# A change to a kernel

A Trainium2 kernel in raw Bass. Each change is traced through the code before it is run; then its result is given, and at the end why.

## The inputs

From the reference program:

~~~python
kernel_name = 'mk_perceiver_d4_seqx_r8_f6c637'
~~~

The reference program's inputs, by name, type and shape:

~~~text
x: float32 [16, 32, 256]
ctx_512: float32 [16, 512, 64]
L0_xattn_Wq: float32 [2048, 256]
L0_xattn_w_kc_q: float32 [16, 128, 192]
L0_xattn_w_kc_kv: float32 [16, 128, 64]
L0_xattn_W_qr: float32 [16, 192, 64]
L0_xattn_W_kr: float32 [16, 64, 64]
L0_xattn_Wo: float32 [256, 2048]
L0_attn_Wq: float32 [256, 256]
L0_attn_bq: float32 [256]
L0_attn_Wk: float32 [256, 256]
L0_attn_bk: float32 [256]
L0_attn_Wv: float32 [256, 256]
L0_attn_bv: float32 [256]
L0_attn_Wo: float32 [256, 256]
L0_attn_bo: float32 [256]
L0_ffn_gate_w: float32 [8, 256]
L0_ffn_w_gate: float32 [8, 256, 176]
L0_ffn_w_up: float32 [8, 256, 176]
L0_ffn_w_down: float32 [8, 176, 256]
L0_ffn_shgate_w: float32 [256]
L0_ffn_shw_gate: float32 [256, 352]
L0_ffn_shw_up: float32 [256, 352]
L0_ffn_shw_down: float32 [352, 256]
L1_xattn_Wq: float32 [256, 256]
L1_xattn_Wkv_expand: float32 [512, 64]
L1_xattn_Wout: float32 [256, 256]
L1_attn_wq: float32 [256, 2048]
L1_attn_bq: float32 [2048]
L1_attn_wk: float32 [256, 512]
L1_attn_bk: float32 [512]
L1_attn_wv: float32 [256, 512]
L1_attn_bv: float32 [512]
L1_attn_wo: float32 [2048, 256]
L1_attn_bo: float32 [256]
L1_ffn_wq_gate: int32 [704, 256]
L1_ffn_s_gate: float32 [704]
L1_ffn_wq_up: int32 [704, 256]
L1_ffn_s_up: float32 [704]
L1_ffn_wq_down: int32 [256, 704]
L1_ffn_s_down: float32 [256]
L2_xattn_Wq: float32 [2048, 256]
L2_xattn_w_kc_q: float32 [16, 128, 192]
L2_xattn_w_kc_kv: float32 [16, 128, 64]
L2_xattn_W_qr: float32 [16, 192, 64]
L2_xattn_W_kr: float32 [16, 64, 64]
L2_xattn_Wo: float32 [256, 2048]
L2_attn_Wq: float32 [256, 256]
L2_attn_Wk: float32 [256, 16]
L2_attn_Wv: float32 [256, 16]
L2_attn_Wo: float32 [256, 256]
L2_attn_bo: float32 [256]
L2_ffn_w1: float32 [704, 256]
L2_ffn_w2: float32 [256, 704]
L2_ffn_w3: float32 [704, 256]
L3_xattn_Wq: float32 [2048, 256]
L3_xattn_w_kc_q: float32 [16, 128, 192]
L3_xattn_w_kc_kv: float32 [16, 128, 64]
L3_xattn_W_qr: float32 [16, 192, 64]
L3_xattn_W_kr: float32 [16, 64, 64]
L3_xattn_Wo: float32 [256, 2048]
L3_attn_in_proj_w: float32 [1288, 256]
L3_attn_conv_w: float32 [768, 4]
L3_attn_conv_b: float32 [768]
L3_attn_dt_bias: float32 [8]
L3_attn_A_log: float32 [8]
L3_attn_D_skip: float32 [8]
L3_attn_norm_w: float32 [512]
L3_attn_out_proj_w: float32 [256, 512]
L3_ffn_w1: float32 [1024, 256]
L3_ffn_w2: float32 [1024, 256]
L3_ffn_w3: float32 [256, 1024]
~~~

## The kernel

This version passes the check below. Parts that the changes do not touch are left out, as marked.

~~~python
from contextlib import ExitStack
import numpy as np
import concourse.bass as bass
from concourse import mybir
F32 = mybir.dt.float32
F32R = mybir.dt.float32r
BF16 = mybir.dt.bfloat16
I32 = mybir.dt.int32
U32 = mybir.dt.uint32
ALU = mybir.AluOpType
ACT = mybir.ActivationFunctionType
AX = mybir.AxisListType
P = 128
BATCH, SEQ, D = 16, 32, 256
TOK = BATCH * SEQ
NT = TOK // P
KD = D // P
# ... lines 18 to 33 left out
    def settle(self, engine):
        engine.wait_ge(self.sem, self.n)
class Core:
    def __init__(self, nc, ctx, dram):
# ... lines 38 to 42 left out
        self.xn_t = sb("xn_t", KD * TOK)[:, :].rearrange("p (k n) -> p k n", k=KD)
# ... lines 44 to 46 left out
        self.ctx_rows = sb("ctx_rows", BATCH * KT * DC)
# ... lines 48 to 50 left out
        self.q_area = sb("q_area", 8192)
# ... lines 52 to 59 left out
        self.bank = [ctx.enter_context(nc.psum_tensor(f"bank{i}", [P, 512], F32)) for i in range(8)]
# ... lines 61 to 82 left out
def cut(ap, at, *shape):
    n = int(np.prod(shape))
    v = ap[:, at:at + n]
    names = "abcde"[:len(shape)]
    if len(shape) == 1:
        return v
    return v.rearrange(f"p ({' '.join(names)}) -> p {' '.join(names)}", **dict(zip(names, shape)))
def start_stage(c):
    nc, d = c.nc, c.dram
    rows = cut(c.ctx_rows, 0, BATCH, KT, DC)
    parts = cut(c.layer_w, 0, BATCH, KT, 2, DC)
    table = cut(c.q_area, 0, 2, KT, DC)
# ... lines 95 to 102 left out
    with nc.Block() as block:
# ... lines 104 to 123 left out
        def _(pe):
# ... lines 125 to 153 left out
            for i in range(steps):
# ... lines 155 to 158 left out
                if 0 <= n < BATCH:
# ... lines 160 to 167 left out
        def _(dve):
            half = DC // 2
            c.arrived(dve, "table")
            for i in range(steps):
                if i < BATCH:
# ... lines 173 to 206 left out
        def _(act):
            for i in range(steps):
                h, n = i - 1, i - 6
                if 0 <= h < H:
# ... lines 211 to 213 left out
                    act.copy(a_sb[h % 2], c.bank[2 + h % 2][:, 0:DC]).then_inc(a_copied, 1)
                if 0 <= n < BATCH:
                    act.wait_ge(turned, n + 1)
                    act.copy(c.ctx_keys[:, n * LCTX:(n + 1) * LCTX], c.bank[6 + n % 2][:, :]).then_inc(copied, 1)
# ... lines 218 to 233 left out
def layer_norm(c):
    nc = c.nc
    eps_added, rstd_ready, normed, turned, copied = c.ln
# ... lines 237 to 240 left out
    rstd = c.small[:, 44:48]
    with nc.Block() as block:
        @block.vector
        def _(dve):
# ... lines 245 to 248 left out
            for t in range(NT):
                dve.tensor_scalar(c.xn[:, t], c.x_res[:, t], mean_var[:, t, 0:1], rstd[:, t:t + 1],
                                  ALU.subtract, ALU.mult).then_inc(normed, 1)
            for pair in range(2):
                dve.wait_ge(turned, 4 * i + 2 * pair + 1)
                dve.tensor_copy(c.xn_t[:, 0, pair * 256:(pair + 1) * 256], c.bank[2 * pair][:, 0:256]).then_inc(copied, 1)
        @block.gpsimd
        def _(pool):
# ... lines 257 to 259 left out
            pool.wait_ge(eps_added, i + 1)
            pool.tensor_tensor(rstd, var, c.small[:, 0:4], ALU.pow).then_inc(rstd_ready, 1)
        @block.scalar
        def _(act):
            for pair in range(2):
                act.wait_ge(turned, 4 * i + 2 * pair + 2)
                act.copy(c.xn_t[:, 1, pair * 256:(pair + 1) * 256], c.bank[2 * pair + 1][:, 0:256]).then_inc(copied, 1)
        @block.tensor
        def _(pe):
            for t in range(NT):
                pe.wait_ge(normed, NT * i + t + 1)
# ... lines 271 to 307 left out
def output_products(c, layer):
# ... lines 309 to 311 left out
    bank = c.bank[0][:, D:2 * D]
# ... lines 313 to 320 left out
    def copy(act, pr):
        act.wait_ge(u_made, pr + 1)
        act.copy(u_all[:, pr], bank).then_inc(u_copied, 1)
    return product, copy, u_copied
def queries_absorbed(c, layer, prefetch):
    nc = c.nc
    q_all = cut(c.q_area, 0, BATCH, H, SEQ)
# ... lines 328 to 331 left out
    with nc.Block() as block:
# ... lines 333 to 337 left out
        def _(pe):
            for pr in range(8):
# ... lines 340 to 342 left out
                for k in range(KD):
                    mm = pe.matmul(c.bank[6 + pr % 2][:, :], w_all[:, k, 2 * pr:2 * pr + 2].rearrange("p a d -> p (a d)"),
                                   c.xn_t[:, k], start=k == 0, stop=k == 1)
                mm.then_inc(q_made, 1)
                u_product(pe, pr)
        def copy_q(eng, copy, pr, odd):
            eng.wait_ge(q_made, pr + 1)
            src = c.bank[6 + pr % 2][DC * odd:DC * odd + DC, :].rearrange("p (b s) -> p b s", b=BATCH)
            for half in range(2):
                copy(q_all[DC * half:DC * half + DC, :, slot(2 * pr + odd)], src).then_inc(q_copied[odd], 1)
# ... lines 353 to 357 left out
        def _(act):
            for pr in range(8):
                copy_q(act, act.copy, pr, 1)
                u_copy(act, pr)
def queries_rotated(c, layer, prefetch):
    nc = c.nc
    q_all = cut(c.q_area, 0, BATCH, H, SEQ)
    qh_sb = [cut(c.work, TOK * i, TOK) for i in range(2)]
    rot = [cut(c.work, 1024 + 1024 * i, 2, TOK)[0:HQ] for i in range(2)]
    part = [cut(c.work, 3072 + TOK * i, BATCH, SEQ)[0:HQ] for i in range(2)]
    g_sb = [cut(c.work, 4096 + 256 * i, 2, 2, DC)[0:HQ] for i in range(4)]
    cos = [c.rope_q[:, s * SEQ:(s + 1) * SEQ].unsqueeze(1).to_broadcast([HQ, BATCH, SEQ]) for s in (0, 1)]
    sin = [c.rope_q[:, s * SEQ:(s + 1) * SEQ].unsqueeze(1).to_broadcast([HQ, BATCH, SEQ]) for s in (2, 3)]
# ... lines 371 to 376 left out
    with nc.Block() as block:
# ... lines 378 to 384 left out
        def _(pe):
            for i in range(H + 2):
                if i < H:
# ... lines 388 to 399 left out
                    for k in range(KD):
                        mm = pe.matmul(c.bank[1 + i % 2][:, :], wq[:, k], c.xn_t[:, k], start=k == 0, stop=k == 1)
# ... lines 402 to 424 left out
        def _(dve):
            for h in range(H):
# ... lines 427 to 431 left out
                lo, hi = (b[0:HQ, :].rearrange("p (b s) -> p b s", b=BATCH) for b in big(h))
                out = [rot[h % 2][:, s].rearrange("p (b s) -> p b s", b=BATCH) for s in range(2)]
# ... lines 434 to 439 left out
        def _(act):
            for i in range(H + 3):
                if i < H:
# ... lines 443 to 445 left out
                    for s in range(2):
                        act.copy(g_sb[i % 4][:, s], c.bank[0][0:HQ, s * DC:(s + 1) * DC].unsqueeze(1).to_broadcast([HQ, 2, DC])
# ... lines 448 to 451 left out
                    act.copy(qh_sb[i % 2], c.bank[1 + i % 2][:, :]).then_inc(qh_copied, 1)
                h = i - 3
                if h >= 0:
                    act.wait_ge(q_made, h + 1)
                    act.copy(q_all[:, :, slot(h)], c.bank[7][:, :].rearrange("p (b s) -> p b s", b=BATCH)).then_inc(q_copied, 1)
                if i < H and i % 2:
                    u_copy(act, i // 2)
def context_attention(c, layer, prefetch):
    nc = c.nc
    L = f"L{layer}"
    q_all = cut(c.q_area, 0, BATCH, TOK)
# ... lines 463 to 473 left out
    rows = cut(c.ctx_rows, 0, BATCH, KT, DC)
    units = 4 * BATCH
    scored, maxed, exped, turned, valued, inverted, normed, mixed_turned, mixed_copied, projected, added = (
        c.stage_sem(f"{L}_{n}") for n in ("scored", "maxed", "exped", "turned", "valued", "inverted",
                                    "normed", "mixed_turned", "mixed_copied", "projected", "added"))
    turned_copied = [c.stage_sem(f"{L}_turned_copied{i}") for i in range(2)]
    q_masked, q_lowed, q_highed = (c.stage_sem(f"{L}_{n}") for n in ("q_masked", "q_lowed", "q_highed"))
    with nc.Block() as block:
# ... lines 482 to 485 left out
        def _(pe):
# ... lines 487 to 504 left out
            def value(n):
                b, m = n // 4, n % 4
                pe.wait_ge(turned_copied[n % 2], n // 2 + 1)
                if m == 0 and b:
                    pe.wait_ge(normed, b)
# ... lines 510 to 513 left out
            def turn_mixed(b):
                pe.wait_ge(normed, b + 1)
# ... lines 516 to 521 left out
            def project(t):
                pe.wait_ge(mixed_copied, 4 * (t + 1))
                if t:
                    pe.wait_ge(added, t)
# ... lines 526 to 539 left out
        def add(dve, t):
            dve.wait_ge(projected, t + 1)
            dve.tensor_tensor(c.x_res[:, t], c.x_res[:, t], c.bank[7][:, 0:D], ALU.add).then_inc(added, 1)
            residual_added(c, dve, t, added, t + 1)
# ... lines 544 to 551 left out
        def _(dve):
            for b in range(2):
                mask_and_low(dve, b)
            for n in range(units + 10):
                if n % 4 == 0 and n and n // 4 + 1 < BATCH:
# ... lines 557 to 566 left out
                if n % 4 == 3 and n >= 7:
                    b = n // 4 - 1
                    if b < BATCH:
# ... lines 570 to 575 left out
                        dve.tensor_tensor(mixed[b % 2].rearrange("p h a d -> p (h a) d"),
                                          c.bank[5][:, 0:4 * DC].rearrange("p (m d) -> p m d", m=4),
                                          inv[:, 4 * b:4 * b + 4].unsqueeze(2).to_broadcast([P, 4, DC]), ALU.mult).then_inc(normed, 1)
                if n >= 25 and (n - 25) % 16 == 0:
                    add(dve, (n - 25) // 16)
        def high(act, b):
# ... lines 582 to 584 left out
            act.copy(q_high[:, b % 2], masked(b)).then_inc(q_highed, 1)
        @block.scalar
        def _(act):
            for b in range(2):
                high(act, b)
            for n in range(units + 10):
                if n % 4 == 1 and n > 1 and n // 4 + 1 < BATCH:
                    high(act, n // 4 + 1)
                m = n - 3
                if 0 <= m < units and m % 2:
# ... lines 595 to 597 left out
                    act.copy(probs_t[1].rearrange("p k n -> p (k n)"), c.bank[4][:, :]).then_inc(turned_copied[1], 1)
# ... lines 599 to 604 left out
                if n >= 9 and n % 4 == 2:
# ... lines 606 to 610 left out
                    act.copy(mixed_t[t % 2][:, :, SEQ * (b % 4):SEQ * (b % 4) + SEQ],
# ... lines 612 to 616 left out
def narrow_attention(c, L, w_q, w_kv, w_o, kind, prefetch, group, bias_qkv=None, bias_o=None, context_t=None):
# ... lines 618 to 623 left out
    k_spread = [cut(c.q_area, 4096 * half, 8, TOK) for half in range(2)]
# ... lines 625 to 631 left out
    names = ("bias_added", "projected", "q_rowed", "kv_rowed", "halved", "turned", "turned_copied", "spread", "spread_act", "scored", "shifted",
             "exped", "summed", "weighted", "p_turned", "valued", "gathered", "o_turned", "o_copied", "made", "added", "k_rotated", "q_rotated")
    s = {n: c.stage_sem(f"{L}_{n}") for n in names}
    one_head_kv = kind == "part"
    with nc.Block() as block:
# ... lines 637 to 640 left out
        def _(pe):
            def project(t):
# ... lines 643 to 647 left out
                for k in range(KD):
                    pe.matmul(bq[:, 0:D], c.xn_t[:, k, tok], w_q[:, k], start=k == 0, stop=k == 1)
                if context_t is not None:
                    mm = pe.matmul(bk[:, :], context_t[:, tok], w_kv, start=True, stop=True)
                else:
                    n = w_kv.shape[2]
                    for k in range(KD):
                        mm = pe.matmul(bk[:, 0:n], c.xn_t[:, k, tok], w_kv[:, k], start=k == 0, stop=k == 1)
# ... lines 656 to 683 left out
            def make(t):
                pe.wait_ge(s["o_copied"], t + 1)
                if t >= 2:
                    pe.wait_ge(s["added"], t - 1)
                for k in range(KD):
                    mm = pe.matmul(c.bank[2 + t % 2][:, 0:D], o_t[:, k, t * P:(t + 1) * P], w_o[:, k], start=k == 0, stop=k == 1)
                mm.then_inc(s["made"], 1)
# ... lines 691 to 697 left out
            for half in range(2):
                pe.wait_ge(s["spread"], 4 * (half + 1))
                pe.wait_ge(s["spread_act"], 4 * (half + 1))
                for b in range(BATCH):
# ... lines 702 to 713 left out
        def rotate(eng, count, x, at, done):
            n = half_rot
            x = x.rearrange("p (h d) -> p h d", h=H)
            part = [cut(c.q_area, at + 128 * i, H, n) for i in range(4)]
# ... lines 718 to 721 left out
            for i, (a, b) in enumerate(((lo, cos), (hi, sin), (lo, sin), (hi, cos))):
                count(eng.tensor_tensor(part[i], a, b, ALU.mult))
            count.settle(eng)
            eng.tensor_tensor(lo, part[0], part[1], ALU.subtract).then_inc(done, 1)
            eng.tensor_tensor(hi, part[2], part[3], ALU.add).then_inc(done, 1)
        @block.vector
        def _(dve):
            def rows(t):
                dve.wait_ge(s["projected"], t + 1)
                bq, bk = c.bank[t % 2], c.bank[2 + t % 2]
                if bias_qkv is not None:
                    dve.tensor_tensor(q_rows[:, t], bq[:, 0:D], bias_qkv[:, 0:D], ALU.add).then_inc(s["q_rowed"], 1)
                    for i, dst in enumerate((k_rows[:, t], v_rows[:, t])):
                        dve.tensor_tensor(dst, bk[:, i * D:(i + 1) * D], bias_qkv[:, (i + 1) * D:(i + 2) * D], ALU.add
                                          ).then_inc(s["kv_rowed"], 1)
                elif one_head_kv:
                    for i, dst in enumerate((k_rows[:, t], v_rows[:, t])):
                        src = bk[:, 16 * i:16 * i + 16].unsqueeze(1).to_broadcast([P, H, 16])
                        dve.tensor_copy(dst.rearrange("p (h d) -> p h d", h=H), src).then_inc(s["kv_rowed"], 1)
                else:
                    for i, dst in enumerate((k_rows[:, t], v_rows[:, t])):
# ... lines 743 to 771 left out
            def add(t):
                dve.wait_ge(s["made"], t + 1)
                dve.tensor_tensor(c.x_res[:, t], c.x_res[:, t], c.bank[2 + t % 2][:, 0:D], ALU.add).then_inc(s["added"], 1)
                residual_added(c, dve, t, s["added"], t + 1)
# ... lines 776 to 806 left out
        def _(act):
            if bias_qkv is None:
                for t in range(NT):
                    act.wait_ge(s["projected"], t + 1)
                    act.copy(q_rows[:, t], c.bank[t % 2][:, 0:D]).then_inc(s["q_rowed"], 1)
            for i, dst in ((1, q_t[:, 1]), (3, k_t[:, 1])):
                act.wait_ge(s["turned"], i + 1)
                act.copy(dst, c.bank[4 + i][:, :]).then_inc(s["turned_copied"], 1)
# ... lines 815 to 818 left out
            def gather(t):
                for j in range(4):
                    act.wait_ge(s["valued"], 4 * t + j + 1)
                    lo = SEQ * j
                    act.copy(o_rows[lo:lo + SEQ, t], c.bank[4 + j][lo:lo + SEQ, 0:D]).then_inc(s["gathered"], 1)
# ... lines 824 to 828 left out
def grouped_attention(c, prefetch):
# ... lines 830 to 835 left out
    q_t = [cut(area, at, BATCH, G, SEQ) for area, at in ((c.work, 0), (c.q_area, 2048))]
    k_t = [cut(c.work, at, TOK) for at in (2048, 5632)]
    v_rows = cut(c.work, 2560, NT, G * DH)
    probs = cut(c.work, 4608, BATCH, SEQ)
    probs_t = cut(c.work, 5120, NT, P)
    o_t = cut(c.q_area, 0, G, TOK)
    maxes, sums, inv = (cut(c.small, 64 + 64 * i, BATCH) for i in range(3))
    bias_q_scaled = c.small[:, 240:256]
    scale = DH ** -0.5
    names = ("v_made", "v_copied", "q_made", "q_copied", "k_made", "k_copied", "scored", "shifted", "exped", "weighted",
             "turned", "turned_copied", "valued", "gathered", "made", "added", "bias_scaled", "bias_added")
    s = {n: c.stage_sem(f"{L}_{n}") for n in names}
    scaled = c.stage_sem("L1f_weights_scaled")
    with nc.Block() as block:
# ... lines 850 to 853 left out
        def _(pe):
            def project(kv):
                if kv >= 2:
                    pe.wait_ge(s["turned_copied"], kv - 1)
                for k in range(KD):
                    mm = pe.matmul(c.bank[0][:, :], w_k[:, k, kv * DH:(kv + 1) * DH], c.xn_t[:, k], start=k == 0, stop=k == 1)
                mm.then_inc(s["k_made"], 1)
                if kv >= 3:
                    pe.wait_ge(s["added"], NT * (kv - 2))
                for g in range(G):
# ... lines 864 to 866 left out
                    for k in range(KD):
                        mm = pe.matmul(c.bank[1 + h % 2][:, :], w_q[:, k, h * DH:(h + 1) * DH], c.xn_t[:, k], start=k == 0, stop=k == 1)
                    mm.then_inc(s["q_made"], 1)
            def score(kv):
# ... lines 871 to 874 left out
                for b in range(BATCH):
# ... lines 876 to 895 left out
            def make(kv):
                pe.wait_ge(s["gathered"], 4 * (kv + 1))
                pe.wait_ge(s["q_copied"], G * min(kv + 3, G))
                if kv:
                    pe.wait_ge(s["added"], NT * kv)
                for t in range(NT):
                    if t >= 2:
                        pe.wait_ge(s["added"], NT * kv + t - 1)
# ... lines 904 to 906 left out
                    mm.then_inc(s["made"], 1)
            c.arrived(pe, "L1_attn")
            for t in range(NT):
                if t >= 2:
                    pe.wait_ge(s["v_copied"], t - 1)
                for k in range(KD):
                    mm = pe.matmul(c.bank[4 + t % 2][:, :], c.xn_t[:, k, t * P:(t + 1) * P], w_v[:, k], start=k == 0, stop=k == 1)
# ... lines 914 to 926 left out
        def _(dve):
# ... lines 928 to 932 left out
            def shift(kv):
# ... lines 934 to 936 left out
                src = c.bank[3][:, :].rearrange("p (b k) -> p b k", b=BATCH)
                c.v(dve.tensor_reduce(maxes, src, AX.X, ALU.max))
                c.v.settle(dve)
                dve.tensor_tensor(probs, src, maxes.unsqueeze(2).to_broadcast([P, BATCH, SEQ]), ALU.subtract).then_inc(s["shifted"], 1)
            def normalise(kv):
# ... lines 942 to 946 left out
                dve.tensor_tensor(probs, probs, inv.unsqueeze(2).to_broadcast([P, BATCH, SEQ]), ALU.mult).then_inc(s["weighted"], 1)
# ... lines 948 to 951 left out
            def add(kv):
                for t in range(NT):
                    dve.wait_ge(s["made"], NT * kv + t + 1)
                    if kv:
                        dve.wait_ge(s["added"], NT * (kv - 1) + t + 1)
                    dve.tensor_tensor(c.x_res[:, t], c.x_res[:, t], c.bank[1 + t % 2][:, 0:D], ALU.add).then_inc(s["added"], 1)
                    if kv == G - 1:
                        residual_added(c, dve, t, s["added"], NT * kv + t + 1)
# ... lines 960 to 977 left out
        def _(act):
            def copy_q(kv):
                if kv >= 2:
                    act.wait_ge(s["scored"], kv - 1)
                for g in range(G):
                    h = G * kv + g
                    act.wait_ge(s["q_made"], h + 1)
                    act.activation(q_t[kv % 2][:, :, g], c.bank[1 + h % 2][:, :].rearrange("p (b s) -> p b s", b=BATCH), ACT.Identity,
# ... lines 986 to 988 left out
            for kv in range(G):
# ... lines 990 to 993 left out
                for j in range(4):
                    act.wait_ge(s["valued"], 4 * kv + j + 1)
                    if kv:
                        act.wait_ge(s["made"], NT * kv)
                    act.copy(o_t.rearrange("p g (t b q) -> p t g b q", t=NT, b=4)[:, :, :, j],
                             c.bank[4 + j][:, :].rearrange("p (t g q) -> p t g q", t=NT, g=G)).then_inc(s["gathered"], 1)
HE = 176
HC = HE // 2
def gated_experts(c, L, experts, w_gate_up, w_down, weight_of, prepare):
    nc = c.nc
    silu = [cut(c.work, 256 * i, HE) for i in range(2)]
    hidden = [cut(c.work, 512 + 256 * i, 2, HC) for i in range(2)]
    hidden_t = [cut(c.work, 1024 + 256 * i, 2, P)[0:HC] for i in range(2)]
    names = ("made", "silued", "gated", "turned", "turned_copied", "downed", "summed", "added")
    s = {n: c.stage_sem(f"{L}_{n}") for n in names}
    units = NT * experts
    with nc.Block() as block:
# ... lines 1011 to 1017 left out
        def _(pe):
            prepare["tensor"](pe)
            def up(n):
# ... lines 1021 to 1023 left out
                for k in range(KD):
                    mm = pe.matmul(c.bank[n % 3][:, 0:2 * HE], c.xn_t[:, k, t * P:(t + 1) * P], w_gate_up(e, k),
                                   start=k == 0, stop=k == 1)
                mm.then_inc(s["made"], 1)
# ... lines 1028 to 1034 left out
            def down(n):
                t, e = divmod(n, experts)
                pe.wait_ge(s["turned_copied"], n + 1)
                if e == 0 and t >= 2:
                    pe.wait_ge(s["added"], t - 1)
# ... lines 1040 to 1051 left out
        def _(dve):
            prepare["vector"](dve)
            for n in range(units + 3):
                if n < units:
                    t, e = divmod(n, experts)
                    dve.wait_ge(s["silued"], n + 1)
# ... lines 1058 to 1062 left out
                    if weight is None:
                        dve.tensor_tensor(out, silu[n % 2], up, ALU.mult).then_inc(s["gated"], 1)
                    else:
                        dve.scalar_tensor_tensor(out, silu[n % 2], weight, up, ALU.mult, ALU.mult).then_inc(s["gated"], 1)
                if n >= 3 and (n - 3) % experts == experts - 1:
                    t = (n - 3) // experts
                    dve.wait_ge(s["downed"], (t + 1) * experts)
                    dve.tensor_tensor(c.x_res[:, t], c.x_res[:, t], c.bank[5 + t % 2][:, 0:D], ALU.add).then_inc(s["added"], 1)
                    residual_added(c, dve, t, s["added"], t + 1)
        @block.scalar
        def _(act):
            prepare["scalar"](act)
            for n in range(units + 2):
                if n < units:
                    act.wait_ge(s["made"], n + 1)
                    if n >= 2:
                        act.wait_ge(s["gated"], n - 1)
                    act.activation(silu[n % 2], c.bank[n % 3][:, 0:HE], ACT.Silu).then_inc(s["silued"], 1)
                m = n - 2
                if m >= 0:
# ... lines 1083 to 1085 left out
                    act.copy(hidden_t[m % 2].rearrange("p a b -> p (a b)"), c.bank[3 + m % 2][0:HC, 0:2 * P]).then_inc(s["turned_copied"], 1)
def nothing(engine):
    pass
def mixture(c, prefetch):
# ... lines 1090 to 1095 left out
    index = c.work[:, 2200:2232].bitcast(U32).rearrange("p (t e) -> p t e", t=NT)
# ... lines 1097 to 1106 left out
    def tensor(pe):
        c.arrived(pe, "L0_ffn")
        c.arrived(pe, "L0_down")
        for t in range(NT):
            for k in range(KD):
                mm = pe.matmul(c.bank[7][:, t * 9:t * 9 + 9], c.xn_t[:, k, t * P:(t + 1) * P], w_route[:, k], start=k == 0, stop=k == 1)
        mm.then_inc(routed, 1)
    def vector(dve):
# ... lines 1115 to 1137 left out
        for t in range(NT):
            v(dve.max_index(index[:, t], chosen[:, t], probs[:, t]))
        v(dve.tensor_tensor(col[:, 5], chosen[:, :, 0], chosen[:, :, 1], ALU.add))
        v.settle(dve)
        v(dve.tensor_copy(index_f, index))
# ... lines 1143 to 1158 left out
def scale_weights(c, dve, part, scaled):
    s_gu, s_dn = cut(c.layer_w, 8980, 2 * 4 * HE), cut(c.q_area, 6912, D)[0:HC]
# ... lines 1161 to 1163 left out
    if part < KD:
        w = cut(c.q_area, 4096, KD, 2 * 4 * HE)[:, part]
# ... lines 1166 to 1170 left out
def scaled_integers(c, prefetch):
    w_gu, w_dn = cut(c.q_area, 4096, KD, 2, 4 * HE), cut(c.layer_w, 6144, 8, D)[0:HC]
# ... lines 1173 to 1175 left out
def quantised_ffn(c, layer, prefetch):
# ... lines 1177 to 1179 left out
    KF, FT, CH = F // 8, 8, F // 2
    at = 1088 if ternary else 4400
    raw_up, raw_dn = cut(c.layer_w, at, KD, 2, F), cut(c.layer_w, at + 4 * F, FT, D)[0:KF]
    if ternary:
        w_up = cut(c.q_area, 0, 2 * F)[:, :].bitcast(BF16).rearrange("p (k g f) -> p k g f", k=KD, g=2)
        w_dn = cut(c.q_area, 2 * F, FT * D // 2).bitcast(BF16).rearrange("p (a d) -> p a d", a=FT)[0:KF]
        ident = c.q_area[:, 2500:2564].bitcast(BF16)
# ... lines 1187 to 1199 left out
    silu = [cut(c.work, 5120 + 512 * i, CH) for i in range(2)]
# ... lines 1201 to 1205 left out
    names = ("weights_summed", "summed", "weights_ready", "x_ready", "turned", "turned_copied", "made", "silued", "gated",
             "h_ready", "h_turned", "h_copied", "downed", "added", "scales_ready", "x_masked",
             "x_lowed", "x_highed", "rounded", "zeroed")
    s = {n: c.stage_sem(f"{L}_{n}") for n in names}
    def quantise(dve, out, x, maxes, mul, groups, size, tmp, done):
# ... lines 1211 to 1220 left out
        if ternary:
# ... lines 1222 to 1225 left out
            dve.tensor_scalar(out, tmp, ROUND, 127.0, ALU.subtract, ALU.min).then_inc(done, 1)
        else:
# ... lines 1228 to 1235 left out
            dve.scalar_tensor_tensor(out.rearrange("p (g n) -> p g n", g=groups), tg, ROUND,
                                     maxes.unsqueeze(2).to_broadcast([P, groups, size]), ALU.subtract, ALU.mult).then_inc(done, 1)
    with nc.Block() as block:
# ... lines 1239 to 1244 left out
        def _(pe):
            def up(t):
                tok = slice(t * P, (t + 1) * P)
                operands = [xq_t[:, :, tok]] if ternary else [x_high[:, :, tok], x_low[:, :, tok]]
                for j in range(2):
# ... lines 1250 to 1252 left out
                    for g in range(2):
                        terms = [(x[:, k], w_up[:, k, g, j * CH:(j + 1) * CH]) for x in operands for k in range(KD)]
                        for i, (x, w) in enumerate(terms):
                            mm = pe.matmul(c.bank[2 * (n % 2) + g][:, 0:CH], x, w, start=i == 0, stop=i == len(terms) - 1)
                    mm.then_inc(s["made"], 1)
# ... lines 1258 to 1265 left out
            def down(t):
                pe.wait_ge(s["h_copied"], 2 * (t + 1))
                pe.wait_ge(s["weights_ready"], 3)
                if t:
                    pe.wait_ge(s["added"], t)
# ... lines 1271 to 1293 left out
        def _(dve):
            v = c.v
            def add(t):
                dve.wait_ge(s["downed"], t + 1)
                dve.scalar_tensor_tensor(c.x_res[:, t], c.bank[6][:, 0:D], back_2[:, t:t + 1] if ternary else mean[:, 2:3],
                                         c.x_res[:, t], ALU.mult, ALU.add).then_inc(s["added"], 1)
                residual_added(c, dve, t, s["added"], t + 1)
            if ternary:
                dve.tensor_copy(ident, c.ident[:, :]).then_inc(s["x_ready"], 1)
            dve.memset(sums, 0.0).then_inc(s["zeroed"], 1)
# ... lines 1304 to 1306 left out
            dve.wait_ge(s["zeroed"], 1)
# ... lines 1308 to 1338 left out
            for t in range(NT):
                for j in range(2):
                    n = 2 * t + j
                    dve.wait_ge(s["silued"], n + 1)
# ... lines 1343 to 1345 left out
                    dve.scalar_tensor_tensor(h_rows[:, j * CH:(j + 1) * CH], c.bank[2 * (n % 2) + 1][:, 0:CH], back, silu[n % 2],
# ... lines 1347 to 1358 left out
        def _(act):
            def sum_absolute(g):
                w, rows = (raw_up[:, :, 0], P) if g == 0 else (raw_dn, KF)
                junk = cut(c.q_area, 4096 + 1024 * g, *w.shape[1:])[0:rows]
                act.activation(junk, w, ACT.Abs, accum_out=sums[0:rows, g:g + 1]).then_inc(s["weights_summed"], 1)
            c.arrived(act, f"L{layer}_ffn")
            act.wait_ge(s["zeroed"], 1)
            if ternary:
# ... lines 1367 to 1369 left out
                act.copy(xq_t[:, 1], bank_of(1)).then_inc(s["turned_copied"], 1)
# ... lines 1371 to 1374 left out
            else:
# ... lines 1376 to 1379 left out
                for k in range(KD):
                    act.wait_ge(s["x_masked"], k + 1)
                    act.copy(x_high[:, k], x_masked[:, k]).then_inc(s["x_highed"], 1)
# ... lines 1383 to 1385 left out
            def silus(t):
                for j in range(2):
                    n = 2 * t + j
                    act.wait_ge(s["made"], n + 1)
# ... lines 1390 to 1392 left out
                    act.activation(silu[n % 2], c.bank[2 * (n % 2)][:, 0:CH], ACT.Silu, scale=back).then_inc(s["silued"], 1)
            silus(0)
            for t in range(NT):
                if t + 1 < NT:
                    silus(t + 1)
                for half in range(2):
                    act.wait_ge(s["h_turned"], 2 * t + half + 1)
                    if t:
                        act.wait_ge(s["downed"], t)
                    act.copy(hq_t[:, 4 * half:4 * half + 4].rearrange("p a n -> p (a n)"), bank_of(4 + half, KF)).then_inc(s["h_copied"], 1)
def mamba(c, prefetch):
    nc = c.nc
    DI, NS, HD, NH, CONV, TAPS = 512, 128, 64, 8, 768, 4
    J = CONV // P
    w_in, w_out = cut(c.layer_w, 0, KD, 1288), cut(c.layer_w, 2576, 4, D)
    conv_w, conv_b = cut(c.layer_w, 3600, J, TAPS), cut(c.layer_w, 3624, J)
    dt_bias, a_log, d_skip = (cut(c.layer_w, 3640 + 8 * i, NH) for i in range(3))
    norm_w = cut(c.layer_w, 3664, DI)
    z_gate = cut(c.work, 0, NT, DI)
# ... lines 1412 to 1419 stand in the diff
    sm = [cut(c.work, 5504 + 32 * i, NT, NH) for i in range(12)]
    dt_raw, low, e, u, ln_u, um1, iszero, r, dt, dA, pos, corr = sm
    a_neg = cut(c.work, 5900, NH)
    sq = [cut(c.work, 5920 + 4 * i, 4) for i in range(2)]
# ... lines 1424 to 1430 stand in the diff
        def _(sp):
            c.load(sp, "masks", (before, c.dram["before"]), (upto, c.dram["upto"]))
            prefetch(sp)
        @block.tensor
# ... lines 1435 to 1457 stand in the diff
                    pe.wait_ge(s["cb_masked"], t)
                pe.matmul(c.bank[1][:, 0:P], xbc[:, 4, tok], xbc[:, 5, tok], start=True, stop=True).then_inc(s["cb_made"], 1)
                if t:
                    pe.wait_ge(s["x_rowed"], t)
                for j in range(4):
                    mm = pe.transpose(c.bank[2][:, j * P:(j + 1) * P], xbc[:, j, tok], c.ident[:, :])
                mm.then_inc(s["x_turned"], 1)
            def segments(t):
                pe.wait_ge(s["steps"], NH * (t + 1))
                if t:
                    pe.wait_ge(s["decayed"], 2 * t)
                for h in range(NH):
                    mm = pe.matmul(c.bank[3 + h // 4][:, (h % 4) * P:(h % 4 + 1) * P], step_cols[t % 2][:, h], upto, start=True, stop=True)
                mm.then_inc(s["seg_made"], 1)
            def mix(t):
# ... lines 1473 to 1476 left out
                for h in range(NH):
# ... lines 1478 to 1480 left out
            def project(t):
                pe.wait_ge(s["normed"], t + 1)
                if t:
                    pe.wait_ge(s["y_copied"], t)
                for j in range(4):
                    mm = pe.transpose(c.bank[6][:, j * P:(j + 1) * P], y[t % 2][:, j * P:(j + 1) * P], c.ident[:, :])
                mm.then_inc(s["y_turned"], 1)
                pe.wait_ge(s["y_copied"], t + 1)
                if t:
                    pe.wait_ge(s["added"], t)
                for j in range(4):
                    mm = pe.matmul(c.bank[7][:, 0:D], y_t[t % 2][:, j * P:(j + 1) * P], w_out[:, j], start=j == 0, stop=j == 3)
                mm.then_inc(s["made"], 1)
            pe.wait_ge(s["silued"], J)
            for n in range(NT + 2):
                if n < NT:
                    start(n)
                if 1 <= n <= NT:
                    mix(n - 1)
                if n < NT:
# ... lines 1501 to 1510 stand in the diff
        @block.vector
# ... lines 1512 to 1523 stand in the diff
            v(dve.tensor_scalar(um1, u, 1.0, None, ALU.subtract))
            v.settle(dve)
            v(dve.tensor_scalar(iszero, um1, 0.0, None, ALU.is_equal))
            v.settle(dve)
            v(dve.tensor_tensor(um1, um1, iszero, ALU.add))
            v.settle(dve)
            v(dve.reciprocal(r, um1))
            v(dve.tensor_tensor(corr, iszero, e, ALU.mult))
# ... lines 1532 to 1537 stand in the diff
            v.settle(dve)
            v(dve.tensor_tensor(dt, r, pos, ALU.add))
# ... lines 1540 to 1560 stand in the diff
                if t >= 2:
                    dve.wait_ge(s["seg_made"], t - 1)
                for h in range(NH):
                    dve.tensor_scalar(step_cols[t % 2][:, h], before, dA[:, t, h:h + 1], None, ALU.mult).then_inc(s["steps"], 1)
                dve.wait_ge(s["cb_made"], t + 1)
                dve.tensor_tensor(cb[t % 2], c.bank[1][:, 0:P], upto, ALU.mult).then_inc(s["cb_masked"], 1)
                dve.wait_ge(s["x_turned"], t + 1)
                dve.tensor_copy(x_rows[t % 2], c.bank[2][:, :]).then_inc(s["x_rowed"], 1)
                dve.wait_ge(s["x_rowed"], t + 1)
                if t >= 2:
                    dve.wait_ge(s["y_made"], t - 1)
                heads = x_rows[t % 2].rearrange("p (h d) -> p h d", h=NH)
                dve.tensor_tensor(x_dt[t % 2].rearrange("p (h d) -> p h d", h=NH), heads, dt[:, t].unsqueeze(2).to_broadcast([P, NH, HD]),
                                  ALU.mult).then_inc(s["xdt"], 1)
                dve.wait_ge(s["xdt"], t + 1)
                dve.tensor_tensor(heads, heads, d_skip.unsqueeze(2).to_broadcast([P, NH, HD]), ALU.mult).then_inc(s["skipped"], 1)
            def mix(t):
                dve.wait_ge(s["cb_masked"], t + 1)
                dve.wait_ge(s["decayed"], 2 * (t + 1))
                dve.tensor_tensor(decay[t % 2], decay[t % 2], cb[t % 2].unsqueeze(1).to_broadcast([P, NH, P]), ALU.mult).then_inc(s["mixed"], 1)
            def gate(t):
                out = y[t % 2]
                dve.wait_ge(s["skipped"], t + 1)
                dve.wait_ge(s["y_made"], t + 1)
                if t >= 2:
                    dve.wait_ge(s["y_turned"], t - 1)
                dve.tensor_tensor(out, c.bank[5][:, :], x_rows[t % 2], ALU.add).then_inc(s["y_gated"], 1)
                dve.wait_ge(s["y_gated"], 2 * t + 1)
                dve.wait_ge(s["z_done"], NT)
                dve.tensor_tensor(out, out, z_gate[:, t], ALU.mult).then_inc(s["y_gated"], 1)
            def normalise(t):
                out, col = y[t % 2], sq[t % 2]
                dve.wait_ge(s["squared"], t + 1)
                dve.tensor_scalar(col[:, 1:2], col[:, 0:1], 1.0 / DI, EPS, ALU.mult, ALU.add).then_inc(s["eps_added"], 1)
                dve.wait_ge(s["rstd"], t + 1)
                dve.scalar_tensor_tensor(out, out, col[:, 2:3], norm_w, ALU.mult, ALU.mult).then_inc(s["normed"], 1)
            def add(t):
                dve.wait_ge(s["made"], t + 1)
                dve.tensor_tensor(c.x_res[:, t], c.x_res[:, t], c.bank[7][:, 0:D], ALU.add).then_inc(s["added"], 1)
                residual_added(c, dve, t, s["added"], t + 1)
            for n in range(NT + 2):
                if n < NT:
                    start(n)
                if 1 <= n <= NT:
                    gate(n - 1)
                if n < NT:
                    mix(n)
                if 1 <= n <= NT:
                    normalise(n - 1)
                if n >= 2:
                    add(n - 2)
# ... lines 1612 to 1635 stand in the diff
                    if n >= 2:
                        act.wait_ge(s["y_made"], n - 1)
                    for half in range(2):
                        act.activation(decay[n % 2][:, 4 * half:4 * half + 4].rearrange("p h l -> p (h l)"), c.bank[3 + half][:, :], ACT.Exp
                                       ).then_inc(s["decayed"], 1)
                if 1 <= n <= NT:
                    t = n - 1
                    act.wait_ge(s["y_gated"], 2 * (t + 1))
                    act.activation(junk, y[t % 2], ACT.Square, accum_out=sq[t % 2][:, 0:1]).then_inc(s["squared"], 1)
                if n >= 2:
                    t = n - 2
                    act.wait_ge(s["y_turned"], t + 1)
                    if t >= 2:
                        act.wait_ge(s["made"], t - 1)
                    act.copy(y_t[t % 2], c.bank[6][:, :]).then_inc(s["y_copied"], 1)
# ... lines 1651 to 1676 left out
def load_layer1_ffn(c, sp):
    d = c.dram
    gu = cut(c.q_area, 4096, KD, 2, 704).bitcast(I32)
# ... lines 1680 to 1682 left out
    c.load(sp, "L1_scales", (c.layer_w[:, 8980:9684], d["L1_s_gate"].partition_broadcast(P)),
           (c.layer_w[:, 9684:10388], d["L1_s_up"].partition_broadcast(P)),
           (c.q_area[0:HC, 6912:6912 + D], d["L1_s_down"].partition_broadcast(HC)))
# ... lines 1686 to 1693 left out
def load_layer3(c, sp):
    d = c.dram
    c.load(sp, "L3_attn", (cut(c.layer_w, 0, KD, 1288), d["L3a_Win"].rearrange("(k p) n -> p k n", p=P)),
           (cut(c.layer_w, 2576, 4, D), d["L3a_Wout"].rearrange("(k p) n -> p k n", p=P)),
           (cut(c.layer_w, 3600, 6, 4), d["L3a_conv_w"].rearrange("(j p) k -> p j k", p=P)), (cut(c.layer_w, 3624, 6), d["L3a_conv_b"]),
           *((cut(c.layer_w, 3640 + 8 * i, 8), d[n].partition_broadcast(P)) for i, n in enumerate(("L3a_dt_bias", "L3a_A_log", "L3a_D_skip"))),
# ... lines 1700 to 1786 left out
def laid_out(inputs):
    v = {k: np.asarray(a) for k, a in inputs.items()}
    a = {"x": v["x"].reshape(TOK, D), "ctx": v["ctx_512"].reshape(BATCH * LCTX, DC), "L1x_ctx": v["ctx_512"][:, :SEQ].reshape(TOK, DC).T}
# ... lines 1790 to 1805 left out
    gate = np.concatenate([v["L0_ffn_w_gate"], v["L0_ffn_shw_gate"].reshape(D, 2, HE).transpose(1, 0, 2)])
    up = np.concatenate([v["L0_ffn_w_up"], v["L0_ffn_shw_up"].reshape(D, 2, HE).transpose(1, 0, 2)])
    a["L0f_Wgu"] = np.stack([gate, up], axis=2)
# ... lines 1809 to 1826 left out
def program(nc, arrays, stages=12):
# ... lines 1828 to 1830 left out
def kernel(**inputs):
# ... lines 1832 to 1837 left out
    return r.results[0]["out"].reshape(BATCH, SEQ, D)
~~~

## The check

Each version is built for the chip and then run in the instruction-level simulator with its race detector on. The run must end, and the outputs must be finite and agree with the reference within bounds. A version can fail by a data race, a semaphore race, a deadlock, NaN or inf, wrong values, a read of memory that it has not written, or a refusal by the build. The simulator fills memory that was never written with NaN and refuses most reads of bytes that still belong to an earlier tile.

## Change 1, to the kernel above

~~~diff
--- before.py
+++ after.py
@@ -1412,8 +1412,10 @@
     xbc = cut(c.work, 2048, J, TOK)
     cb = [cut(c.work, at, P) for at in (5120, 6600)]
     before, upto = cut(c.work, 5248, P), cut(c.work, 5376, P)
-    pad = [cut(c.q_area, 560 * i, BATCH, SEQ + 3) for i in range(2)]
-    conv = [cut(c.q_area, 1120 + 512 * i, BATCH, SEQ) for i in range(2)]
+    pads = [cut(c.q_area, 560 * i, BATCH, SEQ + 3) for i in range(4)]
+    convs = [cut(c.q_area, 2240 + 512 * i, BATCH, SEQ) for i in range(4)]
+    buffer = (0, 1, 0, 1, 2, 3)
+    products = (4, 0, 1, 5, 2, 3)
     step_cols = [cut(c.q_area, 4096 * i, NH, P) for i in range(2)]
     decay = [cut(c.q_area, 4096 * i + 1024, NH, P) for i in range(2)]
     x_rows, x_dt, y, y_t = ([cut(c.q_area, 4096 * i + at, DI) for i in range(2)] for at in (2048, 2560, 3072, 3584))
@@ -1424,7 +1426,7 @@
     junk = cut(c.work, 6000, DI)
     names = ("z_made", "z_done", "xbc_made", "padded", "convolved", "silued", "dt_made", "low", "exped", "u", "ln", "dA_ready",
              "cb_made", "x_turned", "steps", "seg_made", "decayed", "mixed", "cb_masked", "xdt", "y_made", "y_gated", "squared",
-             "eps_added", "rstd", "normed", "y_turned", "y_copied", "made", "added", "zeroed", "a_exped", "x_rowed", "skipped")
+             "eps_added", "rstd", "normed", "y_turned", "y_copied", "made", "added", "zeroed", "a_exped", "x_rowed", "skipped", "convolved_pool")
     s = {n: c.stage_sem(f"L3a_{n}") for n in names}
     with nc.Block() as block:
         @block.sync
@@ -1435,23 +1437,24 @@
         def _(pe):
             c.arrived(pe, "L3_attn")
             c.arrived(pe, "masks")
-            for t in range(NT):
+            for i, j in enumerate(products):
+                if i >= 2:
+                    pe.wait_ge(s["padded"], i - 1)
                 for k in range(KD):
-                    mm = pe.matmul(c.bank[7][:, t * NH:(t + 1) * NH], c.xn_t[:, k, t * P:(t + 1) * P], w_in[:, k, DI + CONV:],
-                                   start=k == 0, stop=k == 1)
-            mm.then_inc(s["dt_made"], 1)
+                    mm = pe.matmul(c.bank[2 + i % 2][:, :], w_in[:, k, DI + j * P:DI + (j + 1) * P], c.xn_t[:, k], start=k == 0, stop=k == 1)
+                mm.then_inc(s["xbc_made"], 1)
+                if i == 1:
+                    for t in range(NT):
+                        for k in range(KD):
+                            mm = pe.matmul(c.bank[7][:, t * NH:(t + 1) * NH], c.xn_t[:, k, t * P:(t + 1) * P], w_in[:, k, DI + CONV:],
+                                           start=k == 0, stop=k == 1)
+                    mm.then_inc(s["dt_made"], 1)
             for t in range(NT):
                 if t >= 2:
                     pe.wait_ge(s["z_done"], t - 1)
                 for k in range(KD):
                     mm = pe.matmul(c.bank[t % 2][:, :], c.xn_t[:, k, t * P:(t + 1) * P], w_in[:, k, 0:DI], start=k == 0, stop=k == 1)
                 mm.then_inc(s["z_made"], 1)
-            for j in range(J):
-                if j >= 2:
-                    pe.wait_ge(s["padded"], j - 1)
-                for k in range(KD):
-                    mm = pe.matmul(c.bank[2 + j % 2][:, :], w_in[:, k, DI + j * P:DI + (j + 1) * P], c.xn_t[:, k], start=k == 0, stop=k == 1)
-                mm.then_inc(s["xbc_made"], 1)
             def start(t):
                 tok = slice(t * P, (t + 1) * P)
                 if t:
@@ -1501,10 +1504,23 @@
                     segments(n)
                 if n >= 2:
                     project(n - 2)
+        def convolve(eng, count, j, done):
+            acc, padded = convs[buffer[j]], pads[buffer[j]]
+            eng.wait_ge(s["padded"], products.index(j) + 1)
+            count(eng.tensor_scalar(acc, padded[:, :, 0:SEQ], conv_w[:, j, 0:1], conv_b[:, j:j + 1], ALU.mult, ALU.add))
+            for k in range(1, TAPS):
+                count.settle(eng)
+                op = eng.scalar_tensor_tensor(acc, padded[:, :, k:k + SEQ], conv_w[:, j, k:k + 1], acc, ALU.mult, ALU.add)
+                if k < TAPS - 1:
+                    count(op)
+                else:
+                    op.then_inc(done, 1)
         @block.gpsimd
         def _(pool):
-            for i in range(2):
-                pool.memset(pad[i], 0.0).then_inc(s["zeroed"], 1)
+            for i in (2, 0, 1, 3):
+                pool.memset(pads[i], 0.0).then_inc(s["zeroed"], 1)
+            for j in (4, 5):
+                convolve(pool, c.g, j, s["convolved_pool"])
             for t in range(NT):
                 pool.wait_ge(s["eps_added"], t + 1)
                 pool.tensor_tensor(sq[t % 2][:, 2:3], sq[t % 2][:, 1:2], c.small[:, 0:1], ALU.pow).then_inc(s["rstd"], 1)
@@ -1512,12 +1528,14 @@
         def _(dve):
             v = c.v
             c.arrived(dve, "L3_attn")
+            convolve(dve, v, 0, s["convolved"])
             dve.wait_ge(s["dt_made"], 1)
             v(dve.tensor_tensor(dt_raw, c.bank[7][:, 0:NT * NH].rearrange("p (t h) -> p t h", t=NT),
                                 dt_bias.unsqueeze(1).to_broadcast([P, NT, NH]), ALU.add))
             v.settle(dve)
             dve.scalar_tensor_tensor(low, dt_raw, -1.0, dt_raw, ALU.mult, ALU.min).then_inc(s["low"], 1)
             v(dve.tensor_scalar(pos, dt_raw, 0.0, None, ALU.max))
+            convolve(dve, v, 1, s["convolved"])
             dve.wait_ge(s["exped"], 1)
             dve.tensor_scalar(u, e, 1.0, None, ALU.add).then_inc(s["u"], 1)
             dve.wait_ge(s["u"], 1)
@@ -1532,6 +1550,8 @@
             v.settle(dve)
             v(dve.tensor_tensor(r, r, e, ALU.mult))
             v(dve.tensor_tensor(pos, pos, corr, ALU.add))
+            dve.wait_ge(s["silued"], 1)
+            convolve(dve, v, 2, s["convolved"])
             v.settle(dve)
             dve.wait_ge(s["ln"], 1)
             v(dve.tensor_tensor(r, r, ln_u, ALU.mult))
@@ -1540,21 +1560,9 @@
             v.settle(dve)
             dve.wait_ge(s["a_exped"], 1)
             v(dve.scalar_tensor_tensor(dA, dt, -1.0, a_neg.unsqueeze(1).to_broadcast([P, NT, NH]), ALU.mult, ALU.mult))
-            for j in range(J):
-                dve.wait_ge(s["padded"], j + 1)
-                if j >= 2:
-                    dve.wait_ge(s["silued"], j - 1)
-                acc = conv[j % 2]
-                v(dve.tensor_scalar(acc, pad[j % 2][:, :, 0:SEQ], conv_w[:, j, 0:1], conv_b[:, j:j + 1], ALU.mult, ALU.add))
-                v.settle(dve)
-                for k in range(1, TAPS):
-                    op = dve.scalar_tensor_tensor(acc, pad[j % 2][:, :, k:k + SEQ], conv_w[:, j, k:k + 1], acc, ALU.mult, ALU.add)
-                    if k < TAPS - 1:
-                        v(op)
-                        v.settle(dve)
-                    else:
-                        op.then_inc(s["convolved"], 1)
-            dve.wait_ge(s["convolved"], J)
+            dve.wait_ge(s["silued"], 2)
+            convolve(dve, v, 3, s["convolved"])
+            v.settle(dve)
             dve.wait_ge(s["silued"], J)
             c.arrived(dve, "masks")
             def start(t):
@@ -1612,24 +1620,40 @@
         @block.scalar
         def _(act):
             c.arrived(act, "L3_attn")
+            def pad(j):
+                i = products.index(j)
+                act.wait_ge(s["xbc_made"], i + 1)
+                if j in (2, 3):
+                    act.wait_ge(s["convolved"], j - 1)
+                act.copy(pads[buffer[j]][:, :, 3:], c.bank[2 + i % 2][:, :].rearrange("p (b s) -> p b s", b=BATCH)).then_inc(s["padded"], 1)
+            def silu(j):
+                act.wait_ge(*((s["convolved"], j + 1) if j < 4 else (s["convolved_pool"], j - 3)))
+                act.activation(xbc[:, j].rearrange("p (b s) -> p b s", b=BATCH), convs[buffer[j]], ACT.Silu).then_inc(s["silued"], 1)
+            def gate(t):
+                act.wait_ge(s["z_made"], t + 1)
+                act.activation(z_gate[:, t], c.bank[t % 2][:, :], ACT.Silu).then_inc(s["z_done"], 1)
+            act.wait_ge(s["zeroed"], 4)
+            pad(4)
+            pad(0)
+            pad(1)
             act.wait_ge(s["low"], 1)
             act.activation(e, low, ACT.Exp).then_inc(s["exped"], 1)
             act.activation(a_neg, a_log, ACT.Exp).then_inc(s["a_exped"], 1)
+            pad(5)
+            pad(2)
             act.wait_ge(s["u"], 1)
             act.activation(ln_u, u, ACT.Ln).then_inc(s["ln"], 1)
-            for t in range(NT):
-                act.wait_ge(s["z_made"], t + 1)
-                act.activation(z_gate[:, t], c.bank[t % 2][:, :], ACT.Silu).then_inc(s["z_done"], 1)
-            act.wait_ge(s["zeroed"], 2)
-            for j in range(J + 1):
-                if j < J:
-                    act.wait_ge(s["xbc_made"], j + 1)
-                    if j >= 2:
-                        act.wait_ge(s["convolved"], j - 1)
-                    act.copy(pad[j % 2][:, :, 3:], c.bank[2 + j % 2][:, :].rearrange("p (b s) -> p b s", b=BATCH)).then_inc(s["padded"], 1)
-                if j:
-                    act.wait_ge(s["convolved"], j)
-                    act.activation(xbc[:, j - 1].rearrange("p (b s) -> p b s", b=BATCH), conv[(j - 1) % 2], ACT.Silu).then_inc(s["silued"], 1)
+            silu(0)
+            silu(1)
+            pad(3)
+            gate(0)
+            silu(4)
+            gate(1)
+            silu(2)
+            gate(2)
+            silu(5)
+            gate(3)
+            silu(3)
             for n in range(NT + 2):
                 if n < NT:
                     act.wait_ge(s["seg_made"], n + 1)
~~~

### Trace

1. Hunks in order.
 - Buffers: two `pad` and two `conv` in `q_area` become four `pads` (560 each from 0) and four `convs` (512 each from 2240); `buffer` and `products` map them.
 - One semaphore name, `convolved_pool`.
 - PE: the xBC products move first, in the order 4, 0, 1, 5, 2, 3 over banks 2 and 3; dt (bank 7) follows product 1; z (banks 0, 1) comes last.
 - New `convolve(eng, count, j, done)`; Pool clears four pads and runs j = 4, 5.
 - DVE: j = 0..3 are spread through the dt chain; the old loop and its `convolved` J wait go.
 - ACT: `pad`, `silu`, `gate` in a hand-written order.

2. Space. BATCH × (SEQ + 3) = 560, so `pads` fill 0..2239; `convs` run 2240 + 4 × 512 = 4288. `q_area` holds 8192, so there is no overflow and no overlap between the two. `convs[3]` (3776..4287) overlaps `step_cols[1]` (4096..5119), and `pads` overlap `step_cols[0]` and `decay[0]`. Can these later writers arrive early? DVE's `start` follows `dve.wait_ge(s["silued"], J)`. PE's follows `pe.wait_ge(s["silued"], J)`, and ACT's decay follows `seg_made`. The six silus read every conv buffer, and each conv has read its pad by then. Closed. The old layout already used the whole of `q_area` in this stage through `step_cols` and its neighbours, so no new bytes are exposed to the prefetch.

3. PE products against ACT pads. ACT's order is pad(4), pad(0), pad(1), pad(5), pad(2), pad(3), which equals `products`, so `padded` value i+1 means position i. Position 2 (j=1, bank 2) waits for padded 1, so position 0 has been copied; position 4 (j=2, bank 2) waits for 3; position 5 (j=3, bank 3) waits for 4. Reads use `c.bank[2 + i % 2]` with the same i. `xbc_made` i+1 matches. No bank is overwritten before its copy.

4. `convolve` waits for `padded` at `products.index(j) + 1`: j=0 at 2, j=1 at 3, j=2 at 5, j=3 at 6, j=4 at 1, j=5 at 4. All correct. Buffers: j=0 and 2 share 0, j=1 and 3 share 1, j=4 has 2, j=5 has 3.

5. Pad reuse. pad(2) waits for `convolved` ≥ 1, so conv 0 has ended; pad(3) waits for ≥ 2. The last tap follows the settles of the earlier taps, so all reads of the pad are done. Conv reuse: convolve 2 follows `silued` ≥ 1 and convolve 3 follows ≥ 2. Do the first two silu increments come from silu(0) and silu(1)? ACT's order of silus is 0, 1, 4, 2, 5, 3, all from one engine. Yes, so neither wait can be met by another tile's increment. `convolved` is only incremented by DVE in the order 0..3, and `convolved_pool` only by Pool, 4 then 5; `silu(4)` waits for 1 and `silu(5)` for 2.

6. First reads. Columns 0..2 of each pad come from Pool's memset. ACT waits for `zeroed` 4 before any pad copy, and each convolution waits for `padded`, so the zeros are ordered for DVE too. The odd memset order 2, 0, 1, 3 does not matter because only the total is awaited. Pool reads `conv_w` and `conv_b` without an `arrived` call of its own. ACT calls `c.arrived(act, "L3_attn")` before its first pad, and Pool's `padded` wait follows that pad, so the load is ordered by the chain.

7. Deadlock, run by hand. Pool clears, `zeroed` = 4. PE makes positions 0 and 1, then dt. ACT pads 4 and 0, PE makes position 2, ACT pads 1 (padded 3), then waits for `low`. DVE: convolve 0 at padded 2, then `dt_made`, then low. ACT: Exp twice, pad(5) (position 3 needed padded 2), pad(2) (position 4 needed padded 3; convolved 1 reached). ACT then waits for `u`: DVE runs convolve 1 at padded 3, then `exped`, then u. ACT: Ln, silu(0), silu(1), pad(3) with position 5 made and convolved 2.

8. Continuing: gate(0) needs z_made 1, and PE reaches z after position 5. silu(4) needs only Pool. gate(1); silu(2) needs convolve 2, whose waits are silued 1 and padded 5, both met. gate(2) needs z_made 3, which needs z_done 1. silu(5) needs Pool's convolve 5 at padded 4. gate(3) needs z_made 4, which needs z_done 2. silu(3) needs convolve 3, behind `ln`, `a_exped`, silued 2, padded 6, all given. `silued` reaches 6 and PE and DVE pass. No cycle.

9. Same-engine hazards. The Trainium skill says of VectorE that its drain does not make a same-engine read after write safe. In `convolve`, each tap k = 1..3 is preceded by `count.settle(eng)`, so acc is settled before each re-read. The last tap increments `done` instead and only ACT reads it, after that wait. dt chain: `r` and `pos` are written before convolve 2, and a `v.settle(dve)` stands after it, before their readers. `dA` is settled by the settle after convolve 3. On Pool the GPSIMD page asks for waits only across cores; the settles are there anyway.

10. PSUM at the end of the phase. Does PE's first `c.bank[1][:, 0:P]` product collide with gate(3) reading bank 1? PE waits for silued 6, from silu(3), issued after gate(3); the Trainium skill's TensorE page calls ACT strict FIFO, and the old order also had the gates covered by later silus. Bank 2's last pad is j=2, whose convolution and silu precede silued 6. Bank 3's is j=3, likewise. Bank 7 is read by DVE for `dt_raw` long before `project`.

11. Legality. Pool takes `tensor_scalar` and `scalar_tensor_tensor` with [P, 1] scalars and SBUF operands only; no PSUM operand reaches it. The Trainium skill does not say whether GpSimd accepts the second form. `c.g` is defined, if anywhere, in the Core lines left out; `rotate(eng, count, ...)` shows the same counter interface. How many semaphores `stage_sem` can give is also left out. The old local names `pad` and `conv` have no other printed reader.

12. Forecast. No ordering fault follows from the printed lines. The riskiest new access is DVE's convolve 2 rewriting `convs[0]` while ACT could still read it, closed by `dve.wait_ge(s["silued"], 1)` with silu(0) as the first silu. What remains is Pool's acceptance of the three-operand instruction. The version should pass.

Verdict before the run: it passes the check (chance of passing: 83 in 100).

### Result

The version was refused by the build.

~~~text
ValueError: I-12560: Engine Pool is invalid for TensorScalarPtr instruction. Must be DVE. A scalar_tensor_tensor runs only on the Vector engine (DVE), and the compiler refuses the program. Use nc.vector.scalar_tensor_tensor
  line 1773, in layer3_self: mamba(c, nothing)
  line 1518, in mamba: @block.gpsimd
  line 1523, in _: convolve(pool, c.g, j, s["convolved_pool"])
  line 1513, in convolve: op = eng.scalar_tensor_tensor(acc, padded[:, :, k:k + SEQ], conv_w[:, j, k:k + 1], acc, ALU.mult, ALU.add)
~~~

## Trying a fix

The message refuses a `scalar_tensor_tensor` issued on Pool: that form runs only on DVE. Step 11 left this open without deciding it. The call chain is `mamba(c, nothing)`, the Pool block's `convolve(pool, c.g, j, s["convolved_pool"])`, then `op = eng.scalar_tensor_tensor(...)`. The first tap, a `tensor_scalar` with [P, 1] scalars, was issued just before it and raised nothing, and `c.g` exists. The change set this off by sharing one tap loop between engines. Pool's j = 4 and 5 need the same arithmetic as a `tensor_scalar` product and a `tensor_tensor` sum, with a settle between them and a scratch for the product. The shared loop is the one place for it; j < 4 keeps the DVE form. No other printed Pool line uses the refused form.

~~~diff
--- before.py
+++ after.py
@@ -1511,5 +1511,11 @@
             for k in range(1, TAPS):
                 count.settle(eng)
-                op = eng.scalar_tensor_tensor(acc, padded[:, :, k:k + SEQ], conv_w[:, j, k:k + 1], acc, ALU.mult, ALU.add)
+                if j < 4:
+                    op = eng.scalar_tensor_tensor(acc, padded[:, :, k:k + SEQ], conv_w[:, j, k:k + 1], acc, ALU.mult, ALU.add)
+                else:
+                    product = cut(c.q_area, 4288 + 512 * (j % 2), BATCH, SEQ)
+                    count(eng.tensor_scalar(product, padded[:, :, k:k + SEQ], conv_w[:, j, k:k + 1], None, ALU.mult))
+                    count.settle(eng)
+                    op = eng.tensor_tensor(acc, acc, product, ALU.add)
                 if k < TAPS - 1:
                     count(op)
~~~

Pool now gets only `tensor_scalar`, `tensor_tensor` and `memset`. The two scratches fill 4288 to 5311, behind `convs` and inside 8192. They overlap `step_cols[1]` and `decay[1]`, whose writers follow all six silus and so both Pool convolutions. Each product is settled before its sum, and each sum before the next product. What remains is a hidden ordering or semaphore fault that the refused build never reached; the hand trace found none. Chance of passing: 85 in 100.

The patched version passed the check.

The run confirms that Pool accepts the split tap and that the scratch columns raise no race; the patched version was not run on a chip. The patch cures the fault and keeps the change. It gives up Pool's fused tap. The last sum for `j = 4` increments `convolved_pool`, not `count`. That `count(...)` raises the semaphore on which `settle` waits rests on lines left out.

## Why change 1 failed

The deciding rule comes from the build's message: a `scalar_tensor_tensor`, here the fused multiply and add of a tap, is for the Vector engine alone. Order, semaphores and buffers play no part. Before the change all six tiles were convolved in the Vector block with `op = dve.scalar_tensor_tensor(...)`, and that placement protected these lines.

On a chip. The build refuses this version, so no program exists and nothing reaches a chip.

The trace in hindsight. Step 11 went wrong. It reached the right instruction, found no statement that GpSimd accepts it, and went on as if silence were acceptance; step 12 named the same doubt and still forecast a pass. The printed code gave a strong hint: every printed `scalar_tensor_tensor` before the change is called on `dve`, while the printed Pool compute lines use only `tensor_tensor` and `memset`. Moving the fused form to Pool therefore had no precedent in the printed lines (nor had `tensor_scalar` on Pool, which the patched version shows to be accepted), and it deserved first rank.

Step 2 is also incomplete: `pads` end at 2239 and so reach into `x_rows[0]` (2048 to 2559), and `convs` cover the rest of that buffer, `x_dt[0]`, `y[0]` and `y_t[0]`, besides the first 192 columns of `step_cols[1]`. Its conclusion stands, because the later writers all follow `silued` reaching J. The wait values in steps 3 to 8 recount correctly, and the patched version keeps that ordering.

To carry over. When a change moves work from one engine to another, directly or through a helper with an `eng` parameter, check that each moved instruction is legal on the new engine. `scalar_tensor_tensor` runs only on the Vector engine and is refused on Pool, while the patched version's `tensor_scalar` followed by `tensor_tensor` is accepted.
